# Order of the sync engine's DMAs at the attention-to-FFN seam, and extra TensorE matmuls in the last attention period

A Trainium2 kernel in raw Bass, reviewed for correctness before it was run.

## The reference

~~~python
import numpy as np
import jax
import jax.numpy as jnp
def _softmax(x, axis=-1):
    return jax.nn.softmax(x, axis=axis)
def _gelu(x):
    return jax.nn.gelu(x, approximate=True)
def _silu(x):
    return jax.nn.silu(x)
def _sigmoid(x):
    return jax.nn.sigmoid(x)
def _layernorm(x, axis=-1, eps=1e-05):
    m = jnp.mean(x, axis=axis, keepdims=True)
    v = jnp.var(x, axis=axis, keepdims=True)
    return (x - m) / jnp.sqrt(v + eps)
def _scatter_add(tgt, idx, src, axis=0):
    return tgt.at[idx].add(src)
def _segment_sum(src, seg, n):
    return jax.ops.segment_sum(src, seg, n)
kernel_name = 'mk_hybrid_d1_jaxref_r8_db9910'
def setup_inputs(seed: int=0):
    np.random.seed(seed)
    _w = jnp.asarray
    def _L0_attn_a_setup():
        import jax, jax.numpy as jnp
        import numpy as np
        D_MODEL = 256
        NUM_HEADS = 16
        DK = D_MODEL // NUM_HEADS
        key = jax.random.key(seed)
        kx, kq, kk, kv, ko = jax.random.split(key, 5)
        s = 1.0 / np.sqrt(D_MODEL)
        return {'x': jax.random.normal(kx, (4, 256, D_MODEL), dtype=jnp.float32), 'Wq': jax.random.normal(kq, (D_MODEL, D_MODEL), dtype=jnp.float32) * s, 'Wk': jax.random.normal(kk, (D_MODEL, D_MODEL), dtype=jnp.float32) * s, 'Wv': jax.random.normal(kv, (D_MODEL, D_MODEL), dtype=jnp.float32) * s, 'Wo': jax.random.normal(ko, (D_MODEL, D_MODEL), dtype=jnp.float32) * s}
    _L0_attn_a_in = _L0_attn_a_setup()
    def _L0_attn_b_setup():
        import jax, jax.numpy as jnp
        import numpy as np
        B, L, H, NH = (2, 256, 256, 16)
        K = H // NH
        EPS = 1e-05
        SCALE = K ** (-0.5)
        def _gla(q, k, v, g):
            def step(S, xs):
                q_t, k_t, v_t, g_t = xs
                S = jnp.exp(g_t)[:, :, None] * S + k_t[:, :, None] * v_t[:, None, :]
                o_t = jnp.einsum('bk,bkv->bv', q_t, S)
                return (S, o_t)
            S0 = jnp.zeros((q.shape[0], q.shape[2], v.shape[2]), dtype=q.dtype)
            xs = (jnp.swapaxes(q, 0, 1), jnp.swapaxes(k, 0, 1), jnp.swapaxes(v, 0, 1), jnp.swapaxes(g, 0, 1))
            _, o = jax.lax.scan(step, S0, xs)
            return jnp.swapaxes(o, 0, 1)
        key = jax.random.key(seed)
        k0, k1, k2, k3, k4 = jax.random.split(key, 5)
        std = 0.02
        return {'hidden_states': jax.random.normal(k0, (B, L, H), dtype=jnp.float32), 'Wq': jax.random.normal(k1, (K, H), dtype=jnp.float32) * std, 'Wk': jax.random.normal(k2, (K, H), dtype=jnp.float32) * std, 'Wog': jax.random.normal(k3, (H, H), dtype=jnp.float32) * std, 'Wig': jax.random.normal(k4, (H, H), dtype=jnp.float32) * std, 'g_weight': jnp.ones((H,), dtype=jnp.float32)}
    _L0_attn_b_in = _L0_attn_b_setup()
    def _L0_ffn_setup():
        import jax, jax.numpy as jnp
        import numpy as np
        HIDDEN = 256
        INTER = 1024
        COMPRESSION = 128.9
        def _n_ctrl(out_size, in_size):
            return max(16, int(out_size * in_size / COMPRESSION))
        def _catmull_rom_grid(n_ctrl, n_samples):
            t = np.linspace(0.0, n_ctrl - 1.0, n_samples, dtype=np.float64)
            i = np.clip(np.floor(t).astype(np.int64), 0, n_ctrl - 2)
            f = (t - i).astype(np.float32)
            idx = np.stack([np.clip(i + k, 0, n_ctrl - 1) for k in (-1, 0, 1, 2)], axis=0)
            return (jnp.asarray(idx.astype(np.int32)), jnp.asarray(f))
        def spline_reconstruct(control_points, out_size, in_size):
            n = out_size * in_size
            idx, f = _catmull_rom_grid(control_points.shape[0], n)
            p0, p1, p2, p3 = (control_points[idx[0]], control_points[idx[1]], control_points[idx[2]], control_points[idx[3]])
            f2 = f * f
            f3 = f2 * f
            w = 0.5 * (2.0 * p1 + (p2 - p0) * f + (2.0 * p0 - 5.0 * p1 + 4.0 * p2 - p3) * f2 + (3.0 * p1 - p0 - 3.0 * p2 + p3) * f3)
            return w.reshape(out_size, in_size)
        key = jax.random.key(seed)
        k0, k1, k2, k3 = jax.random.split(key, 4)
        hidden_states = jax.random.normal(k0, (4, 256, HIDDEN), dtype=jnp.float32)
        gate_cp = jax.random.normal(k1, (_n_ctrl(INTER, HIDDEN),), dtype=jnp.float32) * 0.02
        up_cp = jax.random.normal(k2, (_n_ctrl(INTER, HIDDEN),), dtype=jnp.float32) * 0.02
        down_cp = jax.random.normal(k3, (_n_ctrl(HIDDEN, INTER),), dtype=jnp.float32) * 0.02
        return {'hidden_states': hidden_states, 'gate_cp': gate_cp, 'up_cp': up_cp, 'down_cp': down_cp}
    _L0_ffn_in = _L0_ffn_setup()
    _d = {'L0_attn_a_x': _L0_attn_a_in['x'], 'L0_attn_a_Wq': _L0_attn_a_in['Wq'], 'L0_attn_a_Wk': _L0_attn_a_in['Wk'], 'L0_attn_a_Wv': _L0_attn_a_in['Wv'], 'L0_attn_a_Wo': _L0_attn_a_in['Wo'], 'L0_attn_b_Wq': _L0_attn_b_in['Wq'], 'L0_attn_b_Wk': _L0_attn_b_in['Wk'], 'L0_attn_b_Wog': _L0_attn_b_in['Wog'], 'L0_attn_b_Wig': _L0_attn_b_in['Wig'], 'L0_attn_b_g_weight': _L0_attn_b_in['g_weight'], 'L0_ffn_gate_cp': _L0_ffn_in['gate_cp'], 'L0_ffn_up_cp': _L0_ffn_in['up_cp'], 'L0_ffn_down_cp': _L0_ffn_in['down_cp']}
    _x0 = _d['L0_attn_a_x']
    _d['L0_attn_a_x'] = jax.random.normal(jax.random.fold_in(jax.random.key(seed), 1), (16, 256, 256), dtype=_x0.dtype)
    del _x0
    return _d
def reference(L0_attn_a_x, L0_attn_a_Wq, L0_attn_a_Wk, L0_attn_a_Wv, L0_attn_a_Wo, L0_attn_b_Wq, L0_attn_b_Wk, L0_attn_b_Wog, L0_attn_b_Wig, L0_attn_b_g_weight, L0_ffn_gate_cp, L0_ffn_up_cp, L0_ffn_down_cp):
    def _L0_attn_a_ref(x, Wq, Wk, Wv, Wo):
        import jax, jax.numpy as jnp
        import numpy as np
        D_MODEL = 256
        NUM_HEADS = 16
        DK = D_MODEL // NUM_HEADS
        B, S, D = x.shape
        H, dk = (NUM_HEADS, DK)
        q = (x @ Wq.T).reshape(B, S, H, dk).transpose(0, 2, 1, 3)
        k = (x @ Wk.T).reshape(B, S, H, dk).transpose(0, 2, 1, 3)
        v = (x @ Wv.T).reshape(B, S, H, dk).transpose(0, 2, 1, 3)
        scores = jnp.einsum('bhqd,bhkd->bhqk', q, k) / jnp.sqrt(jnp.float32(dk))
        causal = jnp.tril(jnp.ones((S, S), dtype=bool))
        scores = jnp.where(causal, scores, jnp.finfo(scores.dtype).min)
        probs = jax.nn.softmax(scores, axis=-1)
        attn = jnp.einsum('bhqk,bhkd->bhqd', probs, v)
        attn = attn.transpose(0, 2, 1, 3).reshape(B, S, D)
        return attn @ Wo.T
    def _L0_attn_b_ref(hidden_states, Wq, Wk, Wog, Wig, g_weight):
        import jax, jax.numpy as jnp
        import numpy as np
        B, L, H, NH = (2, 256, 256, 16)
        K = H // NH
        EPS = 1e-05
        SCALE = K ** (-0.5)
        def _gla(q, k, v, g):
            def step(S, xs):
                q_t, k_t, v_t, g_t = xs
                S = jnp.exp(g_t)[:, :, None] * S + k_t[:, :, None] * v_t[:, None, :]
                o_t = jnp.einsum('bk,bkv->bv', q_t, S)
                return (S, o_t)
            S0 = jnp.zeros((q.shape[0], q.shape[2], v.shape[2]), dtype=q.dtype)
            xs = (jnp.swapaxes(q, 0, 1), jnp.swapaxes(k, 0, 1), jnp.swapaxes(v, 0, 1), jnp.swapaxes(g, 0, 1))
            _, o = jax.lax.scan(step, S0, xs)
            return jnp.swapaxes(o, 0, 1)
        x = hidden_states
        q = x @ Wq.T
        k_sig = jax.nn.sigmoid(x @ Wk.T)
        q = jax.nn.silu(q) * SCALE
        gf = jax.nn.log_sigmoid(-k_sig)
        o = _gla(q, k_sig, x, gf)
        go = o @ Wog.T + x @ Wig.T
        rms = o * jax.lax.rsqrt(jnp.mean(o * o, axis=-1, keepdims=True) + EPS) * g_weight
        return rms * go * jax.nn.sigmoid(go)
    def _L0_ffn_ref(hidden_states, gate_cp, up_cp, down_cp):
        import jax, jax.numpy as jnp
        import numpy as np
        HIDDEN = 256
        INTER = 1024
        COMPRESSION = 128.9
        def _n_ctrl(out_size, in_size):
            return max(16, int(out_size * in_size / COMPRESSION))
        def _catmull_rom_grid(n_ctrl, n_samples):
            t = np.linspace(0.0, n_ctrl - 1.0, n_samples, dtype=np.float64)
            i = np.clip(np.floor(t).astype(np.int64), 0, n_ctrl - 2)
            f = (t - i).astype(np.float32)
            idx = np.stack([np.clip(i + k, 0, n_ctrl - 1) for k in (-1, 0, 1, 2)], axis=0)
            return (jnp.asarray(idx.astype(np.int32)), jnp.asarray(f))
        def spline_reconstruct(control_points, out_size, in_size):
            n = out_size * in_size
            idx, f = _catmull_rom_grid(control_points.shape[0], n)
            p0, p1, p2, p3 = (control_points[idx[0]], control_points[idx[1]], control_points[idx[2]], control_points[idx[3]])
            f2 = f * f
            f3 = f2 * f
            w = 0.5 * (2.0 * p1 + (p2 - p0) * f + (2.0 * p0 - 5.0 * p1 + 4.0 * p2 - p3) * f2 + (3.0 * p1 - p0 - 3.0 * p2 + p3) * f3)
            return w.reshape(out_size, in_size)
        gate_w = spline_reconstruct(gate_cp, INTER, HIDDEN)
        up_w = spline_reconstruct(up_cp, INTER, HIDDEN)
        down_w = spline_reconstruct(down_cp, HIDDEN, INTER)
        gate = jnp.einsum('bsh,ih->bsi', hidden_states, gate_w)
        up = jnp.einsum('bsh,ih->bsi', hidden_states, up_w)
        inter = jax.nn.silu(gate) * up
        return jnp.einsum('bsi,hi->bsh', inter, down_w)
    x = L0_attn_a_x
    x = x + _L0_attn_a_ref(_layernorm(x, axis=-1), L0_attn_a_Wq, L0_attn_a_Wk, L0_attn_a_Wv, L0_attn_a_Wo)
    x = x + _L0_ffn_ref(_layernorm(x, axis=-1), L0_ffn_gate_cp, L0_ffn_up_cp, L0_ffn_down_cp)
    x = x + _L0_attn_b_ref(_layernorm(x, axis=-1), L0_attn_b_Wq, L0_attn_b_Wk, L0_attn_b_Wog, L0_attn_b_Wig, L0_attn_b_g_weight)
    x = x + _L0_ffn_ref(_layernorm(x, axis=-1), L0_ffn_gate_cp, L0_ffn_up_cp, L0_ffn_down_cp)
    return x
_drawn_inputs = setup_inputs
def setup_inputs(seed=0):
    import zlib
    import numpy as np
    out = dict(_drawn_inputs(seed))
    spreads = {'L0_attn_b_g_weight': (1.0, 0.2)}
    factors = {'L0_attn_b_Wog': 2.934}
    for name, (base, spread) in spreads.items():
        noise = np.random.default_rng([zlib.crc32(name.encode()), seed]).standard_normal(out[name].shape)
        drawn = base * np.exp(spread * noise) if base else spread * noise
        out[name] = jnp.asarray(drawn.astype(out[name].dtype))
    for name, factor in factors.items():
        out[name] = (out[name] * factor).astype(out[name].dtype)
    return out
~~~

## The kernel before

This version passed the check below.

Parts that the change does not touch are left out, as marked.

~~~python
from contextlib import ExitStack
import numpy as np
import concourse.bass as bass
from concourse import mybir
ACT = mybir.ActivationFunctionType
ALU = mybir.AluOpType
AX = mybir.AxisListType
F32 = mybir.dt.float32
F32R = mybir.dt.float32r
BF16 = mybir.dt.bfloat16
P = 128
B = 16
S = 256
D = 256
NT = B * S // P
TB = S // P
CT = D // P
H = 16
DK = D // H
HH = 8
NP = H // 2
EPS = 1e-5
NEG = -3.0e38
INTER = 1024
MT = INTER // P
N_CTRL = 2033
WIN = 6
FRONT = 2
BACK = 3
N_CP = FRONT + N_CTRL + BACK
NF = 42
NFX = 3 * NF
NB = 14
FSTEP = P + 1
FROWS = 3 * FSTEP
KG = 16
GROUPS = (0, 16, 32, 64, 96)
CROSS = 48
NEAR = (64, 96)
GR = 112
AM = 3 * P
GROW = 2.0 ** 60
BIG = 3.0e38
LEAD = 2
LAG = 4
BEHIND = 3
WDN = D + 4
HALF = 64
K_S = 3 * DK
K_ST = K_S + 2
PR = HH // 2
# ... lines 52 to 113 left out
def build(nc, x, a_wq, a_wk, a_wv, a_wo, b_wq, b_wk, b_wog, b_wig, g_weight, cpw_in, psi_in, feat_in, mom_in,
          starts, out):
    outer = ExitStack()
    with outer:
        def sb(name, shape, dt, where=outer):
            return where.enter_context(nc.sbuf_tensor(name, shape, dt))
        sems = {}
        def sem(name):
            sems[name] = outer.enter_context(nc.semaphore(name))
            return sems[name]
        bank = [outer.enter_context(nc.psum_tensor(f"bank{n}", [P, 512], F32)) for n in range(4)]
        pair_a = outer.enter_context(nc.psum_tensor("pair_a", [P, 2, 512], F32))
        pair_b = outer.enter_context(nc.psum_tensor("pair_b", [P, 2, 512], F32))
        bank_t, bank_p, bank_o, bank_y = bank
        prep_bank = bank + [pair_a[:, 0], pair_a[:, 1], pair_b[:, 0], pair_b[:, 1]]
        fill_bank = prep_bank[2:] + prep_bank[0:2]
        X = sb("X", [P, NT, D], F32)
        ident = sb("ident", [P, P], F32)
        ident16 = sb("ident16", [P, P], BF16)
        causal_neg = sb("causal_neg", [P, 2, 2, P], BF16)
        half_neg = sb("half_neg", [P, 2 * TB], F32)
# ... lines 135 to 168 left out
        with ExitStack() as at:
# ... lines 170 to 181 left out
            V = sb("V", [P, 2, TB, H, 32], F32, at)
# ... lines 183 to 221 left out
        wdx = nc.dram_tensor("wdx", [INTER + 1, D], F32, kind="Internal").ap()
        fx = nc.dram_tensor("fx", [2, 3 * FROWS + P, 2 * S], F32, kind="Internal").ap()
# ... lines 224 to 263 left out
        N_STACK = 6
# ... lines 265 to 311 left out
        def upto(s, b, k):
            return per[s.name] * (b + LEAD) + k
        def mm3(pe, dst, l_hi, l_lo, r_hi, r_lo, first, last):
            pe.matmul(dst, l_hi, r_hi, start=first, stop=False)
            pe.matmul(dst, l_hi, r_lo, start=False, stop=False)
            return pe.matmul(dst, l_lo, r_hi, start=False, stop=last)
        x_t = x.rearrange("b (t p) c -> p (b t) c", p=P)
        out_t = out.rearrange("b (t p) c -> p (b t) c", p=P)
# ... lines 320 to 330 left out
        PAIRS = B // 2
        READY = (4, 7, 10)
# ... lines 333 to 357 left out
        def out_bank(u, q):
            return ((bank_o, bank_y)[q][:, :], pair_b[:, q, :])[1 - u]
        block = outer.enter_context(nc.Block())
        @block.sync
        def _(sp):
# ... lines 363 to 373 left out
            def stack_half(b, u, h, after_use=True):
                sp.wait_ge(a_qkh, upto(a_qkh, b, h + 1))
                sp.sem_inc(passed_sp, 1)
                sp.wait_ge(a_qkl, upto(a_qkl, b, h + 1))
                sp.sem_inc(passed_sp, 1)
                if after_use:
                    sp.wait_ge(a_stp, upto(a_stp, b - 2, 4 * h + 4))
                for a in range(2):
                    src = slice(HALF * a, HALF * a + HALF)
                    for r in range(3):
                        rows = slice(HALF * a + DK * r, HALF * a + DK * r + DK)
                        slots = slice(2 * r, 2 * r + 2) if r < 2 else slice(0, 4, 3)
                        sp.dma_start(stack[rows, u, h].bitcast(F32),
                                     stage[src, h, slots, :].bitcast(F32)).then_inc(a_stk[h], 16)
            def max_rows(b, u, h):
                sp.wait_ge(a_ml, upto(a_ml, b, h + 1))
                for a in range(2):
                    for n in range(2):
                        row = HALF * a + K_S + n
                        sp.dma_start(stack[row:row + 1, u, h, :, 0, :].bitcast(F32),
                                     mrow[PR * a:PR * a + PR, h, n, :].bitcast(F32)).then_inc(a_md[h], 16)
            for b in range(2):
                for h in range(2):
                    if not h:
                        sp.wait_ge(s_stack, 2 * b + 2)
                    if b and h:
                        max_rows(0, 0, 0)
                    stack_half(b, b, h, False)
            sp.wait_ge(s_c, 12)
            sp.dma_start(feat.rearrange("p r c -> p (r c)"), feat_in).then_inc(s_feat, 16)
            def store_down():
                sp.wait_ge(s_wdn, 5)
                sp.dma_start(wdx[0:INTER].rearrange("(n p) d -> p n d", p=P),
                             wdn[:, :, :, 0:D].rearrange("p q h d -> p (q h) d")).then_inc(s_wdx, 16)
                sp.dma_start(wdx[INTER:INTER + 1], wdn[0:1, 0, 0, 0:D]).then_inc(s_wdx, 16)
            def load_down(groups):
                sp.wait_ge(s_wdx, 32)
                for k in groups:
                    sp.dma_start(wd_lo[8 * k:8 * k + 8, :, :].bitcast(F32),
                                 wdx[64 * k + 1:64 * k + 65].rearrange("(m j) d -> j m d", j=8)).then_inc(s_wd, 16)
            def period(b, j, u, prev=True, nxt=True, nxt2=True, nxt3=True):
                if not isinstance(b, int) or b < B - 4:
                    ahead = bass.ds(TB * (b + 4), TB)
                    sp.dma_start(X[:, ahead, :], x_t[:, ahead, :]).then_inc(s_x[3], 16)
                if not nxt:
                    f1_read(0, 0, range(MT // 2))
                max_rows(b, u, 1)
                if isinstance(b, int) and b in (B - 4, B - 3, B - 2):
                    load_down(range(KG // 4 * (b - B + 4), KG // 4 * (b - B + 5 + (b == B - 2))))
                if nxt2:
                    stack_half(b + 2, u, 0)
                if nxt and not nxt2:
                    f1_write_x(0, 0)
                if nxt:
                    max_rows(b + 1, 1 - u, 0)
                if nxt2:
                    stack_half(b + 2, u, 1)
                if isinstance(b, int) and b == 1:
                    store_down()
                    sp.wait_ge(s_zero, 1)
                    for half in range(2):
                        sp.dma_start(copies[half, :, D, :].rearrange("v (p k) -> v p k", k=32),
                                     zeros[48 * half:48 * half + 48, :]).then_inc(s_zeros, 16)
                if nxt and not nxt2:
                    f1_write_moments(0, 0)
                    sp.wait_ge(s_zeros, 32)
                    sp.wait_ge(a_stp, upto(a_stp, B - 2, NP))
                if not nxt:
                    f1_read(0, 0, range(MT // 2, MT))
            copies = fx[:, 0:3 * FROWS, :].rearrange("u (v q) t -> u v q t", q=FROWS)
            def ffn(base, store, first):
                def write(u, slot, at, n, landed):
                    sp.dma_start(copies[u, 0:2, at:at + n, :].rearrange("v p t -> p v t"),
                                 fs[0:n, :, slot, :].bitcast(F32)).then_inc(landed, 16)
                    sp.dma_start(copies[u, 2, at:at + n, :], fs[0:n, 0, slot, :].bitcast(F32)).then_inc(landed, 16)
                def write_x(g, u):
                    sp.wait_ge(f_.xl, upto(f_.xl, base + g, CT))
                    sp.wait_ge(f_.ld, upto(f_.ld, base + g - 2, 16 * MT))
                    for c in range(CT):
                        write(u, c, P * c, P, f_.xw)
                def write_moments(g, u):
                    sp.wait_ge(f_.ml, upto(f_.ml, base + g, 1))
                    write(u, CT, 2 + 2 * FSTEP, P - 2, f_.mw)
                def read(g, u, blocks=range(MT)):
                    sp.wait_ge(f_.xw, upto(f_.xw, base + g, 64))
                    sp.wait_ge(f_.mw, upto(f_.mw, base + g, 32))
                    sp.wait_ge(f_.upp, upto(f_.upp, base + g - 1, 1))
                    for m in blocks:
                        at = 2 + KG * m
                        rows = fx[u, at:at + 9 * FSTEP, :].rearrange("(r q) t -> r q t", q=FSTEP)[:, 0:NB, :]
                        sp.dma_start(stk[0:NFX, u, m, :].bitcast(F32), rows).then_inc(f_.ld, 16)
                def period(g, u, prev=True, nxt=True, nxt2=True, nxt3=True):
                    if nxt2 and prev:
                        write_x(g + 2, u)
                    if nxt:
                        read(g + 1, 1 - u)
                    if prev:
                        store(g - 1)
                    else:
                        first()
                    if nxt2:
                        write_moments(g + 2, u)
                return write_x, write_moments, read, run_pairs(period)
            def store(g):
                sp.wait_ge(f_.res, upto(f_.res, g + PAIRS, 2))
                sp.dma_start(out_t[:, bass.ds(2 * TB * g, 2 * TB), :],
                             X[:, bass.ds(2 * TB * g, 2 * TB), :]).then_inc(s_out, 16)
            def load_gla_constants():
                sp.wait_ge(a_res, upto(a_res, B - 1, 1))
                sp.dma_start(gw_row[:, :], g_weight.rearrange("(o c) -> o c", o=1).to_broadcast([P, D])
                             ).then_inc(s_gload, 16)
                sp.dma_start(win[:, :, :], starts).then_inc(s_gload, 16)
            f1_write_x, f1_write_moments, f1_read, run_f1 = ffn(0, lambda g: None, load_gla_constants)
            f2_write_x, f2_write_moments, f2_read, run_f2 = ffn(PAIRS, store, lambda: None)
            run_periods(sp, period)
            f1_write_x(1, 1)
            f1_write_moments(1, 1)
            f1_write_x(2, 0)
            sp.wait_ge(a_stp, upto(a_stp, B - 1, NP))
            run_f1(sp)
            f2_write_x(0, 0)
            f2_write_moments(0, 0)
            f2_read(0, 0)
            f2_write_x(1, 1)
            f2_write_moments(1, 1)
            f2_write_x(2, 0)
            run_f2(sp)
            for h in range(2):
                sp.wait_ge(f_.res, upto(f_.res, 2 * PAIRS - 1, h + 1))
                tok = slice(TB * (B - 2 + h), TB * (B - 1 + h))
                sp.dma_start(out_t[:, tok, :], X[:, tok, :]).then_inc(s_out, 16)
            sp.wait_ge(s_out, 16 * (PAIRS + 1))
        @block.gpsimd
        def _(pool):
            pool.memset(ident[:, :], 0.0).then_inc(s_ident, 1)
            pool.wait_ge(s_ident, 1)
            pool.affine_select(out=ident[:, :], in_=ident[:, :], compare_op=ALU.not_equal, fill=1.0, base=0,
                               pattern=[[-1, P]], channel_multiplier=1).then_inc(s_ident, 1)
            lead(pool, by_pool + f_.pool + g_.pool)
            pool.memset(causal_neg[:, :, :, :], 0.0).then_inc(s_const, 1)
            pool.memset(half_neg[:, :], -0.5).then_inc(s_const, 1)
            pool.memset(quarter[:, :], 0.25).then_inc(s_const, 1)
            pool.memset(V[:, :, :, :, DK:DK + 1], 1.0).then_inc(s_const, 1)
            pool.memset(V[:, :, :, :, DK + 1:32], 0.0).then_inc(s_const, 1)
            pool.wait_ge(s_const, 5)
            for n in range(2):
                i = pool.affine_select(out=causal_neg[:, n], in_=causal_neg[:, n], compare_op=ALU.is_ge,
                                       fill=NEG, base=HALF * n, pattern=[[-HALF, 2], [1, P]],
                                       channel_multiplier=-1)
            i.then_inc(s_const, 1)
            pool.wait_ge(s_ident, 2)
            pool.tensor_copy(ident16[:, :], ident[:, :]).then_inc(s_const, 1)
            pool.memset(zeros[:, :], 0.0).then_inc(s_zero, 1)
            def rstd(b, u):
                pool.wait_ge(a_ve, upto(a_ve, b, 1))
                pool.tensor_tensor(rs[:, u, :], ve[:, u, :], half_neg[:, 0:TB], ALU.pow).then_inc(a_rs, 1)
            def mask(b, p):
                pool.wait_ge(a_e, upto(a_e, b, p + 1))
                pool.sem_inc(passed_pool, 1)
                diag = prob[:, p % 4, :, 0:2 * P].rearrange("p h (t q) -> p h t q", t=2)
                pool.affine_select(out=diag, in_=diag, compare_op=ALU.is_ge, fill=0.0, base=0,
                                   pattern=[[0, 2], [0, 2], [1, P]], channel_multiplier=-1).then_inc(a_pm, 1)
            def factors(w):
                done = 4 * w
                pool.wait_ge(s_cp, 32)
                pool.wait_ge(s_prep_ps, 7)
                if w:
# ... lines 541 to 547 left out
                pool.wait_ge(s_c, done + 3)
                dst = cx[:, w, :, 0].bitcast(F32) if w < 2 else cd[:, :, :]
                pool.tensor_tensor(dst, prod[:, :, :, 0], prod[:, :, :, 2], ALU.add).then_inc(s_c, 1)
            def low_factors(w):
                pool.wait_ge(s_ch, w + 1)
# ... lines 553 to 606 left out
                tok = X[:, bass.ds(TB * n, TB), :]
                pool.tensor_tensor(tok, tok, scaled, ALU.add).then_inc(g_.res, 1)
            def gla():
                g_rstd(0, 0)
                g_rstd(1, 1)
                pool.wait_ge(s_gload, 32)
                g_rstd(2, 0)
                def period(n, u, prev2=True, prev=True, cur=True, nxt=True, nxt2=True, nxt3=True):
                    if prev2:
                        g_weighted(n - 2)
                        g_residual(n - 2)
                    if nxt3:
                        g_rstd(n + 3, 1 - u)
                    if prev:
                        g_rr(n - 1)
                    if group(n, 2) is not None:
                        f2_rstd(group(n, 2))
                run_gla(pool, period)
                g_weighted(B - 1)
                g_residual(B - 1)
            f1_rstd, run_f1 = ffn(0)
            f2_rstd, run_f2 = ffn(PAIRS)
            run_periods(pool, period)
            pool.wait_ge(a_res, upto(a_res, B - 1, 1))
            pool.memset(causal01[:, :], 1.0).then_inc(s_gc, 1)
            pool.wait_ge(s_gc, 1)
            for at in (0, 2 * P):
                pool.affine_select(out=causal01[:, at:at + P], in_=causal01[:, at:at + P], compare_op=ALU.is_ge,
                                   fill=0.0, base=0, pattern=[[1, P]], channel_multiplier=-1).then_inc(s_gc, 1)
            pool.memset(dec, 0.0).then_inc(s_gc, 1)
            pool.memset(fk, 0.0).then_inc(s_gc, 1)
            run_f1(pool)
            gla()
            run_f2(pool)
        @block.tensor
        def _(pe):
            lead(pe, by_pe + f_.pe + g_.pe)
            pe.wait_ge(s_ident, 2)
            pe.wait_ge(s_w, 16 * 8)
            for n in range(6):
                dst = prep_bank[n][:, :].rearrange("p (c o) -> p c o", c=CT)
                for o in range(CT):
                    for c in range(CT):
                        t = pe.transpose(dst[:, c, P * o:P * o + P], wnat[:, n, o, P * c:P * c + P], ident[:, :])
                t.then_inc(s_prep_ps, 1)
            for n in range(2):
                for c in range(CT):
                    t = pe.transpose(prep_bank[6][:, KG * (2 * n + c):KG * (2 * n + c) + KG],
                                     bnat[:, n, P * c:P * c + P], ident[0:KG, 0:KG])
            t.then_inc(s_prep_ps, 1)
            pe.wait_ge(s_prep_lo, 2)
            def turn_x(b, u):
                pe.wait_ge(a_xn, upto(a_xn, b, 2))
                for c in range(CT):
                    for t in range(TB):
                        i = pe.transpose(bank_t[:, S * c + P * t:S * c + P * t + P], xn[:, t, P * c:P * c + P], ident[:, :])
                i.then_inc(a_xT, 1)
            def proj_qk(b, u, h):
                for n, w in enumerate((wq, wk)):
                    for c in range(CT):
                        cols = slice(P * h, P * h + P)
                        i = mm3(pe, bank_p[:, S * n:S * n + S], w[0][:, c, cols], w[1][:, c, cols],
                                xT_hi[:, u, c, :], xT_lo[:, u, c, :], c == 0, c == CT - 1)
                i.then_inc(a_qkp, 1)
            def proj_v(b, u):
                for t in range(TB):
                    for c in range(CT):
                        tok = slice(P * t, P * t + P)
                        i = mm3(pe, bank_y[:, D * t:D * t + D], xT_hi[:, u, c, tok], xT_lo[:, u, c, tok],
                                wv[0][:, c, :], wv[1][:, c, :], c == 0, c == CT - 1)
                i.then_inc(a_vp, 1)
            def scores(b, u, p, both=False):
                h = p // 4
                if p % 4 == 0:
                    pe.wait_ge(a_stk[h], upto(a_stk[h], b, 16 * N_STACK))
                pe.wait_ge(a_mx, upto(a_mx, b, p - both))
                dst = pair_a if both and p % 2 else pair_b
                for t, at_col in ((1, 0), (0, S)):
                    for n in range(2):
                        rows = slice(HALF * n, HALF * n + K_S)
                        pe.matmul(dst[:, n, at_col:at_col + S], stack[rows, u, h, p % PR, 0, P * t:P * t + P],
                                  stack[rows, u, h, p % PR, 1, :], start=(t == 1), stop=False,
                                  tile_position=(HALF * n, 0))
                return dst
            def hide_future(dst):
                for half in range(2):
                    for n in range(2):
                        rows = slice(HALF * n, HALF * n + HALF)
                        blocks = dst[:, n, P:3 * P].rearrange("p (b k) -> p b k", b=2)
                        keys = ident16[rows, rows].rearrange("p (o k) -> p o k", o=1).to_broadcast([HALF, 2, HALF])
                        i = pe.matmul(blocks[:, :, HALF * half:HALF * half + HALF], causal_neg[rows, n, half, :],
                                      keys, start=False, stop=half == 1, tile_position=(HALF * n, 0))
                i.then_inc(a_sp, 1)
            def turn_max(b, h):
                pe.wait_ge(a_m, upto(a_m, b, 2 * h + 2))
                for t in range(TB):
                    i = pe.transpose(bank_t[0:HH, P * t:P * t + P], mx2[:, h, t, :], ident[:, :])
                i.then_inc(a_mT, 1)
            def shifted(b, u, p):
                h = p // 4
                if p % 4 == 0:
                    pe.wait_ge(a_md[h], upto(a_md[h], b, 64))
                last = isinstance(b, int) and b == B - 1
                pe.wait_ge(a_e, upto(a_e, b, p - 1 if last and p else p))
                dst = pair_b if last and p % 2 else pair_a
                for t, at_col in ((1, 0), (0, S)):
                    for n in range(2):
                        rows = slice(HALF * n, HALF * n + K_ST)
                        i = pe.matmul(dst[:, n, at_col:at_col + S], stack[rows, u, h, p % PR, 1, P * t:P * t + P],
                                      stack[rows, u, h, p % PR, 0, :], start=True, stop=True,
                                      tile_position=(HALF * n, 0))
# ... lines 718 to 762 left out
                for k in range(4):
                    i = pe.transpose(bank_y[0:NFX, P * k:P * k + P],
                                     cx[:, w, 4 * half + k].rearrange("p c f -> p (c f)").bitcast(F32), ident[:, :])
                i.then_inc(s_ct, 1)
            def turn_down(half):
                if half == 0:
                    pe.wait_ge(a_qkl, upto(a_qkl, 2, 2))
                else:
                    pe.wait_ge(s_ce, 5)
                for k in range(4):
                    i = pe.transpose(bank_p[0:NF, P * k:P * k + P], cd[:, 4 * half + k, :], ident[:, :])
                i.then_inc(s_ct, 1)
            def down_rows(n):
                half, c = divmod(n, 2)
                if n == 0:
                    pe.wait_ge(s_feat, 16)
                    pe.wait_ge(s_ce, 6)
                if n == 1:
                    pe.wait_ge(a_at, upto(a_at, 0, 1))
                if n > 1:
                    pe.wait_ge(s_wdn, n - 1)
                for k in range(4):
                    i = pe.matmul((bank_p, bank_y)[c][:, P * k:P * k + P], feat[:, 4 * half + k, P * c:P * c + P],
                                  cdT[:, 4 * half + k, :], start=True, stop=True)
                i.then_inc(s_ct, 1)
            for b in range(2):
                if b:
                    pe.wait_ge(a_xl, upto(a_xl, b - 1, 1))
                turn_x(b, b)
                pe.wait_ge(a_xl, upto(a_xl, b, 1))
                if b:
                    pe.wait_ge(a_qkl, upto(a_qkl, b - 1, 2))
                proj_qk(b, b, 0)
                pe.wait_ge(a_qkl, upto(a_qkl, b, 1))
                if b == 0:
                    proj_qk(b, b, 1)
                else:
                    pe.wait_ge(s_prep_lo, 7)
                    pe.wait_ge(s_const, 7)
                    for p in range(4):
                        hide_future(scores(0, 0, p, both=True))
                    turn_max(0, 0)
                    proj_qk(b, b, 1)
                    for p in range(4, NP):
                        hide_future(scores(0, 0, p, both=True))
                if b == 0:
                    pe.wait_ge(s_prep_lo, 4)
                    proj_v(0, 0)
            pe.wait_ge(a_mx, upto(a_mx, 0, NP))
            def period(b, j, u, prev=True, nxt=True, nxt2=True, nxt3=True):
                for p in range(NP):
                    if p == 0 and not nxt:
                        pe.wait_ge(a_mx, upto(a_mx, B - 1, NP))
                    shifted(b, u, p)
                    if nxt:
                        hide_future(scores(b + 1, 1 - u, p))
                    if p % 2 == 0 and (p or prev):
                        weigh(b if p else b - 1, u if p else 1 - u, (p - 2) % NP)
                    if isinstance(b, int) and b == 0:
                        if p < 4:
                            turn_factors(p)
                        if p == 4:
                            pe.wait_ge(s_ce, 4)
                        if p > 5:
                            turn_down(p - 6)
                    if isinstance(b, int) and b == 1:
                        if p < 2:
                            down_rows(2 * p)
                            down_rows(2 * p + 1)
                        if p == 2:
                            pe.wait_ge(s_wdn, 4)
                    if p == 1:
                        pe.wait_ge(a_ml, upto(a_ml, b, 1))
                        turn_max(b, 1)
                    if p == 2 and nxt2:
                        pe.wait_ge(a_ml, upto(a_ml, b, 2))
                        turn_x(b + 2, u)
                    if p == 2 and nxt and not nxt2:
                        pe.wait_ge(a_ml, upto(a_ml, b, 2))
                        f1_turn(0, 0, bank_t)
                    if p == 2 and prev:
                        pe.wait_ge(a_at, upto(a_at, b - 1, 1))
                        if not nxt:
                            pe.wait_ge(f_.xl, upto(f_.xl, 1, 1))
                        turn_o(b - 1, 1)
                    if p == 3:
                        if nxt2:
                            pe.wait_ge(a_xl, upto(a_xl, b + 2, 1))
                            pe.wait_ge(a_res, upto(a_res, b - 2, 1))
                            pe.wait_ge(a_qkl, upto(a_qkl, b + 1, 2))
                            proj_qk(b + 2, u, 0)
                        if nxt and not nxt2:
                            pe.wait_ge(a_res, upto(a_res, b - 2, 1))
                            pe.wait_ge(a_qkl, upto(a_qkl, b + 1, 2))
                            f1_turn(0, 1, bank_p)
                            pe.wait_ge(f_.xl, upto(f_.xl, 0, 1))
                        if prev:
                            pe.wait_ge(a_ml, upto(a_ml, b, 2))
                            turn_att(b - 1)
                    if p == 4 and nxt:
                        pe.wait_ge(a_at, upto(a_at, b - 1, 2))
                        if not prev:
                            pe.wait_ge(a_v, upto(a_v, 0, 1))
                        proj_v(b + 1, 1 - u)
                    if p == 5:
                        if nxt2:
# ... lines 869 to 905 left out
            def ffn(base, ahead, tail, first):
                def turn_in(g, c, dst):
                    pe.wait_ge(f_.xn, upto(f_.xn, base + g, 4))
                    for t in range(2 * TB):
                        i = pe.transpose(dst[:, P * t:P * t + P], xr[:, t, P * c:P * c + P],
                                         ident[:, :])
                    i.then_inc(f_.xT, 1)
                def moments(g, dst):
                    pe.wait_ge(s_moml, 1)
                    pe.wait_ge(f_.xl, upto(f_.xl, base + g, CT))
                    for c in range(CT):
                        i = mm3(pe, dst[:, :], mom_hi[:, c, :], mom_lo[:, c, :], fs[:, 0, c, :], fs[:, 1, c, :],
                                c == 0, c == CT - 1)
                    i.then_inc(f_.mp, 1)
                def down(g, m):
                    pe.wait_ge(f_.il, upto(f_.il, base + g, m + 1))
                    for t in range(2 * TB):
                        if m == 0 and t % TB == 0:
                            pe.wait_ge(f_.res, upto(f_.res, base + g - 1, 1 + t // TB))
                        tok = slice(P * t, P * t + P)
                        dst = (bank_o, bank_y)[t // TB][:, D * (t % TB):D * (t % TB) + D]
                        i = mm3(pe, dst, in_hi[:, m % LAG, tok], in_lo[:, m % LAG, tok], wd_hi[:, m, :], wd_lo[:, m, :],
                                m == 0 and t % TB == 0, m == MT - 1 and t % TB == TB - 1)
                        if m == MT - 1 and t == TB - 1:
                            i.then_inc(f_.dp, 1)
                    i.then_inc(f_.dp, 1)
                def period(g, u, prev=True, nxt=True, nxt2=True, nxt3=True):
                    for m in range(MT):
                        if m == 0:
                            pe.wait_ge(f_.ld, upto(f_.ld, base + g, 16 * MT))
                        pe.wait_ge(f_.si, upto(f_.si, base + g, m - 1))
                        pe.matmul(pair_a[:, m % 2, :], cst[:, 0, m, :], stk[0:NFX, u, m, :], start=True,
                                  stop=True).then_inc(f_.gp, 1)
                        pe.wait_ge(f_.up, upto(f_.up, base + g, m - 1))
                        pe.matmul(pair_b[:, m % 2, :], cst[:, 1, m, :], stk[0:NFX, u, m, :], start=True,
                                  stop=True).then_inc(f_.upp, 1)
                        if not prev:
# ... lines 943 to 959 left out
                return turn_in, moments, run
            def g_turn(n, u, dst=bank_t):
                pe.wait_ge(g_.xn, upto(g_.xn, n, 2))
                pe.wait_ge(g_.xl, upto(g_.xl, n - 1, 1))
                for c in range(CT):
                    for t in range(TB):
                        i = pe.transpose(dst[:, S * c + P * t:S * c + P * t + P], gx[u][:, t, P * c:P * c + P],
                                         ident[:, :])
                i.then_inc(g_.xT, 1)
# ... lines 969 to 977 left out
            def g_products(n):
# ... lines 979 to 981 left out
                for at, rows, k, q in ((0, GR, 0, 0), (P, CROSS, 0, 1), (2 * P, GR, 1, 1)):
                    k, q = slice(P * k, P * k + P), slice(P * q, P * q + P)
                    i = pe.matmul(pair_a[:, 0, at:at + P], qk[0:rows, 1, k], qk[0:rows, 0, q], start=True, stop=True)
                i.then_inc(g_.ap, 1)
            def g_values(n, u):
                pe.wait_ge(g_.xl, upto(g_.xl, n, 1))
                pe.wait_ge(g_.wh, upto(g_.wh, n - 1, 1))
                for t in range(TB):
                    for c in range(CT):
                        tok = slice(P * t, P * t + P)
                        i = mm3(pe, pair_a[:, 1, D * t:D * t + D], gT_hi[:, u, c, tok], gT_lo[:, u, c, tok],
                                wog[0][:, c, :], wog[1][:, c, :], c == 0, c == CT - 1)
                i.then_inc(g_.xw, 1)
# ... lines 995 to 1083 left out
        def _(act):
# ... lines 1085 to 1113 left out
            def exps(b, p):
                act.wait_ge(a_stp, upto(a_stp, b, p + 1))
                act.wait_ge(a_pv, upto(a_pv, b, p - 3))
                src = pair_b if isinstance(b, int) and b == B - 1 and p % 2 else pair_a
                act.activation(prob[:, p % 4], src[:, :, P:4 * P], ACT.Exp,
                               scale=DK ** -0.5).then_inc(a_e, 1)
# ... lines 1120 to 1141 left out
            def spread_rows(n):
# ... lines 1143 to 1146 left out
                for s in range(2):
                    dst = wdn[:, 1:4, c, 0:D].rearrange("p q (k m s) -> p m k q s", m=MT, s=2)
                    act.activation(dst[:, blocks, :, :, s], src[:, :, :, 4 * s:4 * s + 3], ACT.Copy)
                dst = wdn[:, 0, c, 1:D + 1].rearrange("p (k m s) -> p m k s", m=MT, s=2)
                act.activation(dst[:, blocks], src[:, :, :, 3::4], ACT.Copy).then_inc(s_wdn, 1)
                if n == 3:
                    act.wait_ge(s_wdn, 4)
# ... lines 1154 to 1217 left out
            def ffn(base, ahead, tail, first):
# ... lines 1219 to 1233 left out
                def silu(g, m):
                    act.wait_ge(f_.gp, upto(f_.gp, base + g, m + 1))
                    act.wait_ge(f_.up, upto(f_.up, base + g, m - 1))
                    act.activation(gact[:, m % 2, :], pair_a[:, m % 2, :], ACT.Silu).then_inc(f_.si, 1)
                def high_inner(g, m):
                    act.wait_ge(f_.up, upto(f_.up, base + g, m + 1))
# ... lines 1240 to 1304 left out
            def g_high_values(n, u):
                act.wait_ge(g_.xw, upto(g_.xw, n, 1))
                act.wait_ge(g_.o, upto(g_.o, n - 2, 2))
                act.activation(val[:, u, :, D:2 * D], pair_a[:, 1, :].rearrange("p (t c) -> p t c", t=TB),
                               ACT.Copy).then_inc(g_.wh, 1)
            def g_squares(n, u):
# ... lines 1311 to 1393 left out
        def _(dve):
# ... lines 1395 to 1441 left out
            def maxima(b, p, both=False):
# ... lines 1443 to 1445 left out
                h = p // 4
                src = pair_a if both and p % 2 else pair_b
                dve.tensor_reduce(mx[:, h, :, p % PR, :], src[:, :, 0:3 * P].rearrange("p n (t k) -> p n t k", t=3),
                                  AX.X, ALU.max).then_inc(a_mx, 1)
# ... lines 1450 to 1463 left out
            def divide(b, h):
# ... lines 1465 to 1468 left out
                dve.wait_ge(a_atT, upto(a_atT, b - 1, 1))
                dst = att[:, :, P * h:P * h + P].rearrange("p t (h w) -> p t h w", w=DK)
                dve.tensor_tensor(dst, bank_y4[:, :, :, 0:DK],
                                  rden[:, h].rearrange("p t (h o) -> p t h o", o=1).to_broadcast([P, TB, HH, DK]),
                                  ALU.mult).then_inc(a_at, 1)
# ... lines 1474 to 1582 left out
            def ffn(base, ahead, tail, first):
# ... lines 1584 to 1607 left out
                def gated(g, m):
                    dve.wait_ge(f_.upp, upto(f_.upp, base + g, m + 1))
                    dve.wait_ge(f_.si, upto(f_.si, base + g, m + 1))
                    dve.wait_ge(f_.ih, upto(f_.ih, base + g, m - 1))
                    dve.tensor_tensor(inter[:, m % 2, :], gact[:, m % 2, :], pair_b[:, m % 2, :],
                                      ALU.mult).then_inc(f_.up, 1)
                def low_inner(g, m):
# ... lines 1615 to 1687 left out
            def g_masked(n):
                dve.wait_ge(g_.ap, upto(g_.ap, n, 1))
                dve.wait_ge(g_.o, upto(g_.o, n - 1, 2))
                dve.scalar_tensor_tensor(out=am, in0=pair_a[:, 0, 0:AM], scalar=BIG, in1=causal01[:, :], op0=ALU.min,
                                         op1=ALU.mult).then_inc(g_.am, 1)
            def g_mean_square(n):
# ... lines 1694 to 1766 left out
def kernel(**inputs):
# ... lines 1768 to 1786 left out
    args = [nc.dram_tensor(n, a.shape, mybir.dt.from_np(a.dtype), kind="ExternalInput").ap()
            for n, a in arrays.items()]
    result = nc.dram_tensor("result", (B, S, D), F32, kind="ExternalOutput").ap()
# ... lines 1790 to 1792 left out
~~~

## The change

The change shortens the seam between attention and the first FFN. The sync engine sends the max rows that gate batch `B - 1` before the group 0 spread writes. It also issues the group 1 spread writes inside the last attention period, instead of after it. TensorE has no next-batch scores to compute in that period, so four small bf16 identity matmuls follow each `shifted` call to keep the array's clock from dropping; they land in score columns that the exponentials skip. The wait on the last maxima moves from pair 0 to pair 1, the first pair that writes `pair_b` there.

~~~diff
--- before.py
+++ after.py
@@ -421,10 +421,11 @@
                 if isinstance(b, int) and b in (B - 4, B - 3, B - 2):
                     load_down(range(KG // 4 * (b - B + 4), KG // 4 * (b - B + 5 + (b == B - 2))))
                 if nxt2:
                     stack_half(b + 2, u, 0)
-                if nxt and not nxt2:
-                    f1_write_x(0, 0)
+                if not nxt:
+                    f1_write_x(1, 1)
+                    f1_read(0, 0, range(MT // 2, MT))
                 if nxt:
                     max_rows(b + 1, 1 - u, 0)
                 if nxt2:
                     stack_half(b + 2, u, 1)
@@ -434,13 +435,12 @@
                     for half in range(2):
                         sp.dma_start(copies[half, :, D, :].rearrange("v (p k) -> v p k", k=32),
                                      zeros[48 * half:48 * half + 48, :]).then_inc(s_zeros, 16)
                 if nxt and not nxt2:
+                    f1_write_x(0, 0)
                     f1_write_moments(0, 0)
                     sp.wait_ge(s_zeros, 32)
                     sp.wait_ge(a_stp, upto(a_stp, B - 2, NP))
-                if not nxt:
-                    f1_read(0, 0, range(MT // 2, MT))
             copies = fx[:, 0:3 * FROWS, :].rearrange("u (v q) t -> u v q t", q=FROWS)
             def ffn(base, store, first):
                 def write(u, slot, at, n, landed):
                     sp.dma_start(copies[u, 0:2, at:at + n, :].rearrange("v p t -> p v t"),
@@ -485,9 +485,8 @@
                 sp.dma_start(win[:, :, :], starts).then_inc(s_gload, 16)
             f1_write_x, f1_write_moments, f1_read, run_f1 = ffn(0, lambda g: None, load_gla_constants)
             f2_write_x, f2_write_moments, f2_read, run_f2 = ffn(PAIRS, store, lambda: None)
             run_periods(sp, period)
-            f1_write_x(1, 1)
             f1_write_moments(1, 1)
             f1_write_x(2, 0)
             sp.wait_ge(a_stp, upto(a_stp, B - 1, NP))
             run_f1(sp)
@@ -654,8 +653,11 @@
                     t = pe.transpose(prep_bank[6][:, KG * (2 * n + c):KG * (2 * n + c) + KG],
                                      bnat[:, n, P * c:P * c + P], ident[0:KG, 0:KG])
             t.then_inc(s_prep_ps, 1)
             pe.wait_ge(s_prep_lo, 2)
+            def keep_clock(n, dst):
+                for _ in range(n):
+                    pe.matmul(dst[:, 0:P], ident16[:, :], ident16[:, :], start=True, stop=True)
             def turn_x(b, u):
                 pe.wait_ge(a_xn, upto(a_xn, b, 2))
                 for c in range(CT):
                     for t in range(TB):
@@ -810,11 +812,13 @@
                     proj_v(0, 0)
             pe.wait_ge(a_mx, upto(a_mx, 0, NP))
             def period(b, j, u, prev=True, nxt=True, nxt2=True, nxt3=True):
                 for p in range(NP):
-                    if p == 0 and not nxt:
+                    if p == 1 and not nxt:
                         pe.wait_ge(a_mx, upto(a_mx, B - 1, NP))
                     shifted(b, u, p)
+                    if not nxt:
+                        keep_clock(4, (pair_a, pair_b)[p % 2][:, 0, :])
                     if nxt:
                         hide_future(scores(b + 1, 1 - u, p))
                     if p % 2 == 0 and (p or prev):
                         weigh(b if p else b - 1, u if p else 1 - u, (p - 2) % NP)
~~~

## The check

The check is the build for the chip, then a run in the instruction-level simulator with its race detector on. The run must end, and the outputs must be finite and agree with the reference within bounds. The ways it can end:

A. it passes
B. a data race: two accesses to the same memory (SBUF, PSUM or DRAM) that nothing orders, a PSUM bank conflict among them
C. a semaphore race: a wait that different increments can meet, or an increment or clear that is not ordered with a wait and can change what the wait sees
D. deadlock or hang: instructions wait on each other for ever, whether the build finds the cycle, the simulator stops, or the run times out
E. NaN or inf turns up in an output or on the way
F. wrong values: finite, but they differ from the reference by more than the check allows
G. a read of memory that was never written or still holds another tile's data, or an access out of bounds
H. the build refuses the kernel: no space, an operand or instruction that the hardware rules do not allow, or a check of the builder such as low-precision accumulation
I. the chip stops the program with an error

## The review, before the run

**PSUM banks under `keep_clock` (least trust).** In the last period `shifted(b, u, p)` writes `pair_b if last and p % 2 else pair_a`. `keep_clock(4, (pair_a, pair_b)[p % 2][:, 0, :])` then writes columns 0:128 of bank 0 of that same pair, on all 128 partitions.

The reader is ScalarE: `act.wait_ge(a_stp, upto(a_stp, b, p + 1))`, then an Exp over `src[:, :, P:4 * P]`. That covers columns 128 to 511 of both banks.

- Bytes: 0:128 against 128:512, so they are disjoint. Columns 0:128 hold late keys against early queries, which nobody reads. The values survive: `start=True` clears written-bits over the bank but not data, and the `shifted` matmuls are already closed.
- Bank: the same 2 KiB bank and the same four quadrants. The Trainium skill's PSUM page says a TensorE write and a ScalarE read in one bank and quadrant collide even at disjoint columns.
- Order: `exps(b, p)` is released by `a_stp` from `shifted(p)`; the increment itself is in left-out lines. The four dummies come later on PE and carry no `then_inc`. PE next waits on `a_e` in a later `shifted`, which is after the dummies. Nothing therefore orders dummies p against exps p in either direction.
- Time: the dummies take about 4 × 56 to 107 ns, and the Exp streams 2 × 384 = 768 columns in about 640 ns. At p = 0 ScalarE may be waiting for exactly this release.

The visible older code keeps engines apart by whole bank. Scores wait on `a_mx` before rewriting a pair, `down` waits on `f_.res` per bank, and gate and up products alternate banks by `m % 2`. This is the first visible place that relies on columns alone.

**The moved `a_mx` wait.** At p = 0 `shifted` and the dummies touch only `pair_a`, and `shifted` waits for the previous exps through `a_e`. The final maxima read `pair_b`, first rewritten at p = 1 after the wait. Safe.

**Dummy operands.** `ident16` is covered by PE's earlier `pe.wait_ge(s_const, 7)`: five memsets, one select and one copy make 7. The matmul is bf16 into fp32, N = 128, 512 bytes of one bank. It is legal and finite. PE's own write-after-write is in program order.

**Sync engine, period B - 2.** `max_rows(b + 1, 1 - u, 0)` now precedes `f1_write_x(0, 0)`, so that write also waits for `a_ml(B - 1, 1)`. A cycle would need that maximum to wait for `f_.xw` of group 0. The visible last-period code waits for `f_.xl(1, 1)` only at p = 2, after the `a_ml(b, 1)` wait at p = 1. A cycle looks unlikely, though part of the schedule is left out.

**Sync engine, last period.** `f1_write_x(1, 1)` waits for `f_.xl` of group 1 and a lead-in count of `f_.ld`. `max_rows(b, u, 1)`, which PE needs at p = 4, is still issued first. PE needs the second half of `f1_read` only at the FFN's `f_.ld` wait. No visible cycle.

**Semaphore counts.** `write_x` still gives 4 × 16 = 64 on `f_.xw` per group. The two half reads give 8 × 16 on `f_.ld`. The second half repeats a `f_.xw(0, 64)` wait that its first half already met, so group 1 increments cannot falsely release it. `write_x(2, 0)` still follows both halves and waits for `f_.ld` of group 0.

**DRAM and SBUF.** `f1_write_x(1, 1)` writes `fx[1]`, while the reads are of `fx[0]`. `s_zeros` was waited for at the end of B - 2. The second half still fills `stk` after `a_stp(B - 2, NP)` and `max_rows`. Safe.

**Numerics.** No consumed value changes.

The remaining doubt is whether the detector judges PSUM by bank or by byte.

Chances: A 25, B 64, C 2, D 5, E 0.5, F 1, G 1, H 1, I 0.5.

Forecast: B.

## The result

The version failed with a data race.

~~~text
PsumBankConflict: PSUM bank conflict (core 0): Activation READ(pair_a) and the earlier PE WRITE(pair_a) both use PSUM bank 4, partitions 0-31, and nothing orders them: the earlier instruction is PE instruction #3108 and engine Activation is only synchronized with PE instructions through #3104. Two engines may not access one 2048-byte PSUM bank within the same 32-partition quadrant at the same time, reads included and whether or not their bytes overlap (here partitions 0-127 on PE and 0-127 on Activation): the bank is one single-ported RAM per partition and the hardware does not arbitrate. On trn2 the NEFF runs to completion and NRT reports TRAINIUM_NC_ERROR_TYPE_PSUM_COLLISION (NRT_EXEC_COMPLETED_WITH_ERR, code 1004), a colliding read can return corrupted data and a colliding Activation or DVE write is mostly dropped; measured for every pairing of a PE write, an Activation read or write and a DVE read or write in one block, clean across quadrants and across banks. Order the two with a semaphore wait, or put them on different banks. (neuron-cc's scheduler fences such pairs, in a pass concourse does not run; Tile serializes the accesses to each PSUM bank.)
Prior Instruction I-3605 :  PE Matmult out=[dt.float32@pair_a_set:[[1024, 128], [1, 128]]] in=[dt.bfloat16@ident16_set:[[128, 128], [1, 128]], dt.bfloat16@ident16_set:[[128, 128], [1, 128]]] start_tensor_calc=True stop_tensor_calc=True tile_size=(128, 128) tile_position=(0, 0) 
Current Instruction I-7438 : ACT Activation wait:S[a_pv]>=133 out=[dt.float32@prob_set:[[3072, 128], [1, 768]]] in=[dt.float32@pair_a_set+128:[[1024, 128], [512, 2], [1, 384]], 0, 0.25, 0] func=ActivationFunctionType.Exp  update:S[a_e]++1
~~~

## The repair

A later version passed the same check. Against the failing version:

~~~diff
--- before.py
+++ after.py
@@ -648,21 +648,18 @@
                     for c in range(CT):
                         t = pe.transpose(dst[:, c, P * o:P * o + P], wnat[:, n, o, P * c:P * c + P], ident[:, :])
                 t.then_inc(s_prep_ps, 1)
             for n in range(2):
                 for c in range(CT):
                     t = pe.transpose(prep_bank[6][:, KG * (2 * n + c):KG * (2 * n + c) + KG],
                                      bnat[:, n, P * c:P * c + P], ident[0:KG, 0:KG])
             t.then_inc(s_prep_ps, 1)
             pe.wait_ge(s_prep_lo, 2)
-            def keep_clock(n, dst):
-                for _ in range(n):
-                    pe.matmul(dst[:, 0:P], ident16[:, :], ident16[:, :], start=True, stop=True)
             def turn_x(b, u):
                 pe.wait_ge(a_xn, upto(a_xn, b, 2))
                 for c in range(CT):
                     for t in range(TB):
                         i = pe.transpose(bank_t[:, S * c + P * t:S * c + P * t + P], xn[:, t, P * c:P * c + P], ident[:, :])
                 i.then_inc(a_xT, 1)
             def proj_qk(b, u, h):
                 for n, w in enumerate((wq, wk)):
                     for c in range(CT):
@@ -810,20 +807,18 @@
                 if b == 0:
                     pe.wait_ge(s_prep_lo, 4)
                     proj_v(0, 0)
             pe.wait_ge(a_mx, upto(a_mx, 0, NP))
             def period(b, j, u, prev=True, nxt=True, nxt2=True, nxt3=True):
                 for p in range(NP):
                     if p == 1 and not nxt:
                         pe.wait_ge(a_mx, upto(a_mx, B - 1, NP))
                     shifted(b, u, p)
-                    if not nxt:
-                        keep_clock(4, (pair_a, pair_b)[p % 2][:, 0, :])
                     if nxt:
                         hide_future(scores(b + 1, 1 - u, p))
                     if p % 2 == 0 and (p or prev):
                         weigh(b if p else b - 1, u if p else 1 - u, (p - 2) % NP)
                     if isinstance(b, int) and b == 0:
                         if p < 4:
                             turn_factors(p)
                         if p == 4:
                             pe.wait_ge(s_ce, 4)
~~~

## Which parts matter

Each of these was run through the same check:

- only the part of the repair at lines 819 to 820 (from `if not nxt:`) of the failing version: passed the check

## Why

The fault is the call added to the last attention period:

`keep_clock(4, (pair_a, pair_b)[p % 2][:, 0, :])`

It stands directly after `shifted(b, u, p)` and writes `dst[:, 0:P]` in bank 0 of the pair that `shifted` has just filled. ScalarE reads that pair through `act.activation(prob[:, p % 4], src[:, :, P:4 * P], ACT.Exp, ...)`.

The tool's operands match these two lines. The PE write is `pair_a_set:[[1024, 128], [1, 128]]`, which is columns 0 to 127 of bank 0 of the pair. The ScalarE read is `pair_a_set+128:[[1024, 128], [512, 2], [1, 384]]`, which is columns 128 to 511 of both banks. The four single banks are allocated first, so bank 4 is `pair_a[:, 0]`. The bytes are disjoint, but the bank and all four quadrants are shared.

The order of events is as follows:

1. PE runs the matmuls of `shifted`. They release the Exp through `act.wait_ge(a_stp, upto(a_stp, b, p + 1))`. The increment itself is in a left-out line.
2. PE goes straight on to the four dummies, which carry no `then_inc`.
3. ScalarE may start the Exp while those dummies still write.

No edge runs the other way either. For even `p` above 0, the visible wait in `shifted`, `upto(a_e, b, p - 1 if last and p else p)`, protects the pair only against the Exp of two pairs earlier. It does not cover the Exp of the same `p`.

The numbers agree. The Exp is ordered after PE through #3104, and the conflicting write is #3108, four instructions later. That fits four dummies after the last instruction known to be ordered. The printed wait `S[a_pv]>=133` also fits the first trip: `upto(a_pv, b, p - 3)` with `B - 1 = 15`, `LEAD = 2` and 8 counts per batch gives 8 × 17 + 0 − 3 = 133. The 8 is an inference, because `per` is filled in left-out lines. The same pattern repeats at every `p` of that period, on `pair_b` for odd `p`, but only the `pair_a` conflict was reported.

In the repair, removing the two lines from `if not nxt:` at lines 819 to 820 was run alone and passed. Those two lines decide the matter. Removing `def keep_clock` only drops a function that is no longer called.

This is a cure and not a silenced check, because the unordered PE writes to the bank no longer exist. It also gives up the purpose of the dummies.

The rest of the change stays in the passing version. The reordered sync-engine DMAs, `f1_write_x(1, 1)` inside the last period and the `a_mx` wait moved to `p == 1` had no part in the failure.

The evidence does not settle whether the dummies could be kept. Sending them to a bank that no other engine touches at that time, or releasing the Exp only after the last dummy, would supply what the message asks for. Both are not run. No run shows whether the dummies would have held the clock up.

## On a chip

It can do harm on a chip: the Trainium skill's PSUM page reports a TensorE write and a ScalarE read in one bank and quadrant, disjoint columns included, as raising `PSUM_COLLISION` (status 1004), with colliding reads mostly returning wrong data. Here that could put wrong scores into the exponentials of the last batch. Whether the two overlap in time in this kernel was not run on a chip.

## The review in hindsight

The review was right in letter, cause and place. The deciding step was to compare banks after comparing bytes: "so they are disjoint", then "the same 2 KiB bank and the same four quadrants". It then looked for an edge and found that the dummies "come later on PE and carry no `then_inc`", so that nothing orders "dummies p against exps p in either direction".

Its safe verdicts on the moved `a_mx` wait and on the sync engine's new order are supported by the partial run. That run kept both and passed.

It left a quarter of its weight on a pass because it did not know whether the detector judges by bank or by byte. The report settles that as bank and quadrant, "whether or not their bytes overlap".

## What to carry to other kernels

When a change adds matmuls that nobody reads, look up which bank they write and which other engine reads or writes any column of that bank then. Disjoint columns do not separate two engines: the Trainium skill's PSUM page asks for ordering by bank and quadrant. Work placed after the instruction that releases a reader is not covered by that release, so in that bank it needs an ordering of its own, and a move to a different bank needs the same check there.
